# Small classes and a plain dict replace the namespace objects across the language-model tower kernel

A Trainium2 kernel in raw Bass, reviewed for correctness before it was run.

## The reference

~~~python
import numpy as np
import jax
import jax.numpy as jnp
def _softmax(x, axis=-1):
    return jax.nn.softmax(x, axis=axis)
def _gelu(x):
    return jax.nn.gelu(x, approximate=True)
def _silu(x):
    return jax.nn.silu(x)
def _sigmoid(x):
    return jax.nn.sigmoid(x)
def _layernorm(x, axis=-1, eps=1e-05):
    m = jnp.mean(x, axis=axis, keepdims=True)
    v = jnp.var(x, axis=axis, keepdims=True)
    return (x - m) / jnp.sqrt(v + eps)
def _scatter_add(tgt, idx, src, axis=0):
    return tgt.at[idx].add(src)
def _segment_sum(src, seg, n):
    return jax.ops.segment_sum(src, seg, n)
kernel_name = 'mk_lm_tower_d1_tok_ids1024_r4_715298'
def setup_inputs(seed: int=0):
    np.random.seed(seed)
    _w = jnp.asarray
    def _rec_inputs():
        import jax
        import jax.numpy as jnp
        _rk = jax.random.key(seed)
        x = jax.random.randint(jax.random.fold_in(_rk, 1), (16, 1024), 0, 15000, jnp.int32)
        fside_BS_expr_values = 4.61189 + 3.33308 * jax.random.normal(jax.random.fold_in(_rk, 21), (16, 1024), jnp.float32)
        return (x, fside_BS_expr_values)
    x, fside_BS_expr_values = _rec_inputs()
    def _L0_tok_setup():
        import jax, jax.numpy as jnp
        import numpy as np
        B, S, H, HID, V, NSPEC = (8, 1024, 256, 128, 15000, 5)
        EPS = 1e-12
        SLOPE = 0.01
        def _leaky(x):
            return jnp.where(x >= 0, x, SLOPE * x)
        key = jax.random.key(seed)
        ks = jax.random.split(key, 12)
        gene_ids = jax.random.randint(ks[0], (B, S), 0, V)
        cont = jax.random.uniform(ks[1], (B, S), jnp.float32, 0.0, 10.0)
        spec_mask = jax.random.uniform(ks[2], (B, S)) < 0.05
        spec_vals = -jax.random.randint(ks[3], (B, S), 1, NSPEC + 1).astype(jnp.float32)
        expr_values = jnp.where(spec_mask, spec_vals, cont)
        gene_emb = jax.random.normal(ks[4], (V, H), jnp.float32) * 0.02
        W1 = jax.random.normal(ks[5], (HID,), jnp.float32) * 0.5
        b1 = jax.random.normal(ks[6], (HID,), jnp.float32) * 0.1
        W2 = jax.random.normal(ks[7], (HID, H), jnp.float32) * 0.05
        b2 = jax.random.normal(ks[8], (H,), jnp.float32) * 0.1
        special_emb = jax.random.normal(ks[9], (NSPEC, HID), jnp.float32) * 0.02
        special_emb = special_emb.at[2].set(0.0)
        pos_emb = jax.random.normal(ks[10], (S, H), jnp.float32) * 0.02
        gamma = jnp.ones((H,), jnp.float32)
        beta = jnp.zeros((H,), jnp.float32)
        return dict(gene_ids=gene_ids, expr_values=expr_values, gene_emb=gene_emb, W1=W1, b1=b1, W2=W2, b2=b2, special_emb=special_emb, pos_emb=pos_emb, gamma=gamma, beta=beta)
    _L0_tok_all = _L0_tok_setup()
    _L0_tok_in = {k: v for k, v in _L0_tok_all.items() if k in ('gene_emb', 'W1', 'b1', 'W2', 'b2', 'special_emb', 'pos_emb', 'gamma', 'beta')}
    del _L0_tok_all
    def _L0_attn_setup():
        import jax, jax.numpy as jnp
        import numpy as np
        TWO_PI = 6.283185307179586
        key = jax.random.key(seed)
        k1, k2, k3, k4, k5, k6 = jax.random.split(key, 6)
        B, T, D = (2, 2048, 256)
        x = jax.random.normal(k1, (B, T, D), dtype=jnp.float32)
        s = 1.0 / np.sqrt(D)
        Wk = jax.random.uniform(k2, (D, D), jnp.float32, -s, s)
        Wv = jax.random.uniform(k3, (D, D), jnp.float32, -s, s)
        Wo = jax.random.uniform(k4, (D, D), jnp.float32, -s, s)
        freqs = jax.random.uniform(k5, (D,), jnp.float32, 0.0, TWO_PI)
        return {'x': x, 'Wk': Wk, 'Wv': Wv, 'Wo': Wo, 'freqs': freqs}
    _L0_attn_all = _L0_attn_setup()
    _L0_attn_in = {k: v for k, v in _L0_attn_all.items() if k in ('Wk', 'Wv', 'Wo', 'freqs')}
    del _L0_attn_all
    def _L0_ffn_setup():
        import jax, jax.numpy as jnp
        import numpy as np
        BLOCK = 32
        W_BITS = 4
        ACT_BITS = 16
        def act_qdq(x):
            qmax = 2.0 ** (ACT_BITS - 1) - 1.0
            scale = jnp.maximum(jnp.max(jnp.abs(x)) / qmax, 1e-12)
            return jnp.clip(jnp.round(x / scale), -qmax - 1.0, qmax) * scale
        def fixed_qdq_u16(x):
            scale = 1.0 / 65536.0
            return jnp.clip(jnp.round(x / scale), 0.0, 65535.0) * scale
        def lpbq_dequant(w):
            O, I = w.shape
            qmax = 2.0 ** (W_BITS - 1) - 1.0
            wb = w.reshape(O, I // BLOCK, BLOCK)
            s = jnp.maximum(jnp.max(jnp.abs(wb), axis=-1, keepdims=True) / qmax, 1e-12)
            wq = jnp.clip(jnp.round(wb / s), -qmax - 1.0, qmax) * s
            return wq.reshape(O, I)
        key = jax.random.key(seed)
        k1, k2, k3, k4 = jax.random.split(key, 4)
        B, S, H, I = (2, 1024, 256, 768)
        x = jax.random.normal(k1, (B, S, H), jnp.float32)
        w_gate = jax.random.normal(k2, (I, H), jnp.float32) * 0.02
        w_up = jax.random.normal(k3, (I, H), jnp.float32) * 0.02
        w_down = jax.random.normal(k4, (H, I), jnp.float32) * 0.02
        return {'x': x, 'w_gate': w_gate, 'w_up': w_up, 'w_down': w_down}
    _L0_ffn_all = _L0_ffn_setup()
    _L0_ffn_in = {k: v for k, v in _L0_ffn_all.items() if k in ('w_gate', 'w_up', 'w_down')}
    del _L0_ffn_all
    return {'x': x, 'fside_BS_expr_values': fside_BS_expr_values, 'L0_tok_gene_emb': _L0_tok_in['gene_emb'], 'L0_tok_W1': _L0_tok_in['W1'], 'L0_tok_b1': _L0_tok_in['b1'], 'L0_tok_W2': _L0_tok_in['W2'], 'L0_tok_b2': _L0_tok_in['b2'], 'L0_tok_special_emb': _L0_tok_in['special_emb'], 'L0_tok_pos_emb': _L0_tok_in['pos_emb'], 'L0_tok_gamma': _L0_tok_in['gamma'], 'L0_tok_beta': _L0_tok_in['beta'], 'L0_attn_Wk': _L0_attn_in['Wk'], 'L0_attn_Wv': _L0_attn_in['Wv'], 'L0_attn_Wo': _L0_attn_in['Wo'], 'L0_attn_freqs': _L0_attn_in['freqs'], 'L0_ffn_w_gate': _L0_ffn_in['w_gate'], 'L0_ffn_w_up': _L0_ffn_in['w_up'], 'L0_ffn_w_down': _L0_ffn_in['w_down']}
def reference(x, fside_BS_expr_values, L0_tok_gene_emb, L0_tok_W1, L0_tok_b1, L0_tok_W2, L0_tok_b2, L0_tok_special_emb, L0_tok_pos_emb, L0_tok_gamma, L0_tok_beta, L0_attn_Wk, L0_attn_Wv, L0_attn_Wo, L0_attn_freqs, L0_ffn_w_gate, L0_ffn_w_up, L0_ffn_w_down):
    import jax
    import jax.numpy as jnp
    def _L0_tok_ref(gene_ids, expr_values, gene_emb, W1, b1, W2, b2, special_emb, pos_emb, gamma, beta):
        import jax, jax.numpy as jnp
        import numpy as np
        B, S, H, HID, V, NSPEC = (8, 1024, 256, 128, 15000, 5)
        EPS = 1e-12
        SLOPE = 0.01
        def _leaky(x):
            return jnp.where(x >= 0, x, SLOPE * x)
        x = expr_values
        special = x < 0
        mapped = jnp.clip(-(x.astype(jnp.int32) + 1), 0, NSPEC - 1)
        spec_e = special_emb[mapped]
        cont_e = _leaky(x[..., None] * W1 + b1)
        h = jnp.where(special[..., None], spec_e, cont_e)
        expr_e = _leaky(h) @ W2 + b2
        emb = gene_emb[gene_ids] + expr_e + pos_emb[None, :, :]
        mu = jnp.mean(emb, axis=-1, keepdims=True)
        var = jnp.mean(jnp.square(emb - mu), axis=-1, keepdims=True)
        out = (emb - mu) * jax.lax.rsqrt(var + EPS) * gamma + beta
        return out
    def _L0_attn_ref(x, Wk, Wv, Wo, freqs):
        import jax, jax.numpy as jnp
        import numpy as np
        TWO_PI = 6.283185307179586
        B, T, C = x.shape
        k_real = x @ Wk.T
        v_real = x @ Wv.T
        v = v_real.astype(jnp.complex64)
        t = jnp.arange(T, dtype=jnp.float32)
        rotors = jnp.exp(1j * (t[:, None] * freqs[None, :])).astype(jnp.complex64)
        memory_trace = jnp.cumsum(v * rotors[None, :, :], axis=1)
        retrieved = jnp.real(memory_trace * jnp.conj(rotors)[None, :, :])
        return retrieved @ Wo.T
    def _L0_ffn_ref(x, w_gate, w_up, w_down):
        import jax, jax.numpy as jnp
        import numpy as np
        BLOCK = 32
        W_BITS = 4
        ACT_BITS = 16
        def act_qdq(x):
            qmax = 2.0 ** (ACT_BITS - 1) - 1.0
            scale = jnp.maximum(jnp.max(jnp.abs(x)) / qmax, 1e-12)
            return jnp.clip(jnp.round(x / scale), -qmax - 1.0, qmax) * scale
        def fixed_qdq_u16(x):
            scale = 1.0 / 65536.0
            return jnp.clip(jnp.round(x / scale), 0.0, 65535.0) * scale
        def lpbq_dequant(w):
            O, I = w.shape
            qmax = 2.0 ** (W_BITS - 1) - 1.0
            wb = w.reshape(O, I // BLOCK, BLOCK)
            s = jnp.maximum(jnp.max(jnp.abs(wb), axis=-1, keepdims=True) / qmax, 1e-12)
            wq = jnp.clip(jnp.round(wb / s), -qmax - 1.0, qmax) * s
            return wq.reshape(O, I)
        x = act_qdq(x)
        up = act_qdq(x @ lpbq_dequant(w_up).T)
        gate = act_qdq(x @ lpbq_dequant(w_gate).T)
        sig = fixed_qdq_u16(jax.nn.sigmoid(gate))
        gate = act_qdq(gate * sig)
        o = act_qdq(gate * up)
        return o @ lpbq_dequant(w_down).T
    h = _L0_tok_ref(x, fside_BS_expr_values, L0_tok_gene_emb, L0_tok_W1, L0_tok_b1, L0_tok_W2, L0_tok_b2, L0_tok_special_emb, L0_tok_pos_emb, L0_tok_gamma, L0_tok_beta)
    h = h + _L0_attn_ref(_layernorm(h, axis=-1), L0_attn_Wk, L0_attn_Wv, L0_attn_Wo, L0_attn_freqs)
    h = h + _L0_ffn_ref(_layernorm(h, axis=-1), L0_ffn_w_gate, L0_ffn_w_up, L0_ffn_w_down)
    return h
_drawn_inputs = setup_inputs
def setup_inputs(seed=0):
    import zlib
    import numpy as np
    out = dict(_drawn_inputs(seed))
    spreads = {'L0_tok_gamma': (1.0, 0.2), 'L0_tok_beta': (0.0, 0.1)}
    factors = {'L0_tok_special_emb': 4.471,
     'L0_ffn_w_gate': 8.0,
     'L0_ffn_w_up': 8.0,
     'L0_ffn_w_down': 8.0}
    for name, (base, spread) in spreads.items():
        noise = np.random.default_rng([zlib.crc32(name.encode()), seed]).standard_normal(out[name].shape)
        drawn = base * np.exp(spread * noise) if base else spread * noise
        out[name] = jnp.asarray(drawn.astype(out[name].dtype))
    for name, factor in factors.items():
        out[name] = (out[name] * factor).astype(out[name].dtype)
    return out
~~~

## The kernel before

This version passed the check below.

Parts that the change does not touch are left out, as marked.

~~~python
from contextlib import ExitStack
from types import SimpleNamespace
import numpy as np
import concourse.bass as bass
from concourse import mybir
ACT = mybir.ActivationFunctionType
ALU = mybir.AluOpType
AX_X = mybir.AxisListType.X
F32, F16, BF16 = mybir.dt.float32, mybir.dt.float16, mybir.dt.bfloat16
I32, I16, U16 = mybir.dt.int32, mybir.dt.int16, mybir.dt.uint16
RMAX = bass.bass_isa.ReduceOp.max
P = 128
B, T, H, HID, INNER = 16, 1024, 256, 128, 768
NSPEC = 5
N = B * T
CH = 512
TPC = CH // P
NC = N // CH
KH = H // P
KI = INNER // P
PAIR = 2
UNITS = KI // PAIR
UW = PAIR * CH
BLOCK = 32
NB = KH * KI * P // BLOCK
WW = KH * KI * P
PARTS = 3
VROWS = PARTS * PARTS + PARTS
EROWS = PARTS * NSPEC
QMAX = 32767.0
SLOPE = 0.01
MAGIC = 12582912.0
WTOP = 16384.0
TWO_PI = 2 * np.pi
PI_A = 6.28125
PI_B = float(np.floor((TWO_PI - PI_A) * 2**20) / 2**20)
PI_C = float(np.float32(TWO_PI - PI_A - PI_B))
PI_LOW = 3.1415925
def wait(eng, sem, value):
    if isinstance(value, int) and value <= 0:
        return
    eng.wait_ge(sem, value)
def chunk(j, k, offset, unroll):
    at = k - offset
    c = unroll * j + at
    if isinstance(c, int) and not 0 <= c < NC:
        return None
    return SimpleNamespace(c=c, half=(unroll // 2) * j + at // 2, s2=at % 2, s4=at % 4)
def run_steps(eng, step, offsets, unroll, first, last):
    total = NC + max(offsets)
    def go(j, k):
        chunks = [chunk(j, k, o, unroll) for o in offsets]
        if any(x is not None for x in chunks):
            step(*chunks)
    for s in range(first * unroll):
        go(s // unroll, s % unroll)
    with eng.Fori(first, last) as j:
        for k in range(unroll):
            go(j, k)
    for s in range(last * unroll, total):
        go(s // unroll, s % unroll)
def prepare(nc, io, w, dram):
    with ExitStack() as ctx:
        def sb(name, shape, dt):
            return ctx.enter_context(nc.sbuf_tensor(name, shape, dt))
        def sem(name):
            return ctx.enter_context(nc.semaphore(name))
        expr = sb("expr", [P, P], F32)
        rest = sb("rest", [P, P], F32)
        below = sb("below", [P, NSPEC + 1, P], F32)
        xpart = sb("xpart", [P, PARTS, P], BF16)
        keep = sb("keep", [P, P], BF16)
        onehot = sb("onehot", [P, NSPEC, P], BF16)
        wrow = sb("wrow", [VROWS, HID], F32)
        wpart = sb("wpart", [VROWS, PARTS, HID], BF16)
        spec = sb("spec", [HID, NSPEC], F32)
        leaky = sb("leaky", [HID, NSPEC], F32)
# ... lines 78 to 96 left out
        psG = ctx.enter_context(nc.psum_tensor("psG", [P, 512], F32))
        psX = [ctx.enter_context(nc.psum_tensor(f"psX{i}", [P, 2048], F16)) for i in range(2)]
# ... lines 99 to 106 left out
        def _(dve):
            count = [0]
            def link(ins, name=None):
                count[0] += 1
                ins.then_inc(dve_step, 1)
# ... lines 112 to 120 left out
            link(dve.memset(w.erow[:, :], 0.0), "cleared")
            dve.wait_ge(expr_in, 16)
            link(dve.tensor_scalar(rest[:, :], expr[:, :], 0.0, None, ALU.max))
            for i in range(PARTS):
# ... lines 125 to 147 left out
            mark["parts"] = count[0]
            dve.wait_ge(table_in, 16)
            for i in range(T // P):
                link(dve.tensor_tensor(w.pos[:, i, :], w.pos[:, i, :], b2[:, :], ALU.add))
# ... lines 152 to 163 left out
            for m in range(3):
                if m == 0:
                    dve.wait_ge(wnat_in, 16 * 3)
                link(dve.tensor_reduce(wmax[:, :], wnat[m][:, :, :], AX_X, ALU.max, apply_absolute_value=True))
                link(dve.tensor_reduce(wtop[:, :], wmax[:, :], AX_X, ALU.max), f"wtop{m}")
                link(dve.tensor_scalar(wscale[:, :], wmax[:, :], 1.0 / 7.0, 1e-12, ALU.mult, ALU.max))
                link(dve.reciprocal(winv[:, :], wscale[:, :]))
                link(dve.tensor_tensor(wq[:, :, :], wnat[m][:, :, :],
                                       winv[:, :].unsqueeze(2).to_broadcast([P, NB, BLOCK]), ALU.mult))
                link(dve.tensor_scalar(wq[:, :, :], wq[:, :, :], MAGIC, MAGIC, ALU.add, ALU.subtract))
                link(dve.tensor_scalar(wq[:, :, :], wq[:, :, :], 7.0, -8.0, ALU.min, ALU.max))
                link(dve.tensor_tensor(wq[:, :, :], wq[:, :, :],
                                       wscale[:, :].unsqueeze(2).to_broadcast([P, NB, BLOCK]), ALU.mult))
                dve.wait_ge(wall_ready, m + 1)
                link(dve.tensor_scalar(wpow[:, :].bitcast(I32), wall[:, :].bitcast(I32), 0x7F800000, None,
                                       ALU.bitwise_and))
                link(dve.tensor_scalar(wpow[:, :], wpow[:, :], 2.0**-40, None, ALU.max))
                link(dve.reciprocal(wfac[:, :], wpow[:, :]))
                link(dve.tensor_scalar(wfac[:, :], wfac[:, :], WTOP, None, ALU.mult))
                link(dve.tensor_scalar(w.unscale[:, m:m + 1], wpow[:, :], 1.0 / WTOP, None, ALU.mult))
                flat = wq[:, :, :].rearrange("p b i -> p (b i)")
                link(dve.tensor_scalar(flat, flat, wfac[:, 0:1], None, ALU.mult))
                link(dve.tensor_copy(whalf[m][:, 0, :], flat))
                link(dve.tensor_tensor(whalf[m][:, 1, :], flat, whalf[m][:, 0, :], ALU.subtract), f"w{m}")
        @block.sync
        def _(sp):
            sp.dma_start(expr[:, :], io.expr).then_inc(expr_in, 16)
            for dst, src in ((wrow[:, :], io.w1_rows), (spec[:, :], io.special_t), (w.w2[:, :], io.w2),
                             (freq[:, :], io.freqs), (b2[:, :], io.b2), (w.gamma[:, :], io.gamma),
                             (w.beta[:, :], io.beta), (w.wv[:, :, :], io.wv_t), (w.wo[:, :, :], io.wo_t)):
                sp.dma_start(dst, src).then_inc(small_in, 16)
            sp.dma_start(w.pos[:, :, :], io.pos).then_inc(table_in, 16)
            sp.dma_start(wnat[0][:, :, :], io.w_gate).then_inc(wnat_in, 16)
            sp.dma_start(wnat[1][:, :, :], io.w_up).then_inc(wnat_in, 16)
            sp.dma_start(wnat[2][:, :, :], io.w_down).then_inc(wnat_in, 16)
            sp.wait_ge(dve_step, mark["rows"])
            for r in range(VROWS):
                src = xpart[:, r // PARTS, :] if r < PARTS * PARTS else keep[:, :]
                sp.dma_start(dram.rows[r].rearrange("(p f) -> p f", p=P), src).then_inc(rows_out, 16)
            for r in range(PARTS):
                sp.dma_start(dram.rows[VROWS + r * NSPEC:VROWS + (r + 1) * NSPEC].rearrange("s (p f) -> p s f", p=P),
                             onehot[:, :, :]).then_inc(rows_out, 16)
            sp.wait_ge(dve_step, mark["parts"])
            for j in range(PARTS):
                last = VROWS - PARTS + j + 1
                sp.dma_start(w.vrow[j:last:PARTS, :], wpart[j:last:PARTS, j, :]).then_inc(parts_out, 16)
                sp.dma_start(w.erow[NSPEC * j:NSPEC * (j + 1), :], gpart[:, j, :]).then_inc(parts_out, 16)
            sp.wait_ge(rows_out, 16 * (VROWS + PARTS))
            sp.wait_ge(parts_out, 16 * 2 * PARTS)
        @block.gpsimd
# ... lines 214 to 236 left out
        def _(pe):
            pe.wait_ge(dve_step, mark["leaky"])
            pe.matmul(psG[0:NSPEC, 0:H], leaky[:, :], w.w2[:, :], start=True, stop=True).then_inc(spec_done, 1)
            pe.wait_ge(ident_ready, 2)
            for m in range(3):
# ... lines 242 to 254 left out
def attend(nc, io, w, dram):
    with ExitStack() as ctx:
        def sb(name, shape, dt=F32):
            return ctx.enter_context(nc.sbuf_tensor(name, shape, dt))
        def psum(name, cols):
            return ctx.enter_context(nc.psum_tensor(name, [P, cols], F32))
        def sem(name):
            return ctx.enter_context(nc.semaphore(name))
        ids = sb("ids", [P, 2, TPC], I32)
        vrows = sb("vrows", [P, 2, CH], BF16)
        erows = sb("erows", [P, 2, CH], BF16)
        gene = sb("gene", [P, 2, TPC, H])
        pre = sb("pre", [P, 2, CH])
        hid = sb("hid", [P, 2, CH])
        h0 = sb("h0", [P, 4, TPC, H])
        x1 = sb("x1", [P, TPC, H])
        x1t = sb("x1t", [P, KH, CH])
        spun = sb("spun", [P, 2, KH, CH])
        memory = sb("memory", [P, 2, 2, KH, CH])
        back_re = sb("back_re", [P, KH, CH])
        back_im = sb("back_im", [P, KH, CH])
        read = sb("read", [P, 2, KH, CH])
        h1 = sb("h1", [P, 2, TPC, H])
        x2 = sb("x2", [P, TPC, H])
        x2t = sb("x2t", [P, 2, KH, CH])
        chunk_max = sb("chunk_max", [P, 1])
        ps_pre, ps_turn = psum("ps_pre", CH), psum("ps_turn", CH)
        ps_emb, ps_out, ps_v = psum("ps_emb", TPC * H), psum("ps_out", TPC * H), psum("ps_v", KH * CH)
        def norm_buffers(name):
            return SimpleNamespace(
                stats=sb(f"{name}_stats", [P, TPC, 6]), mv=sb(f"{name}_mv", [P, TPC, 2]), sd=sb(f"{name}_sd", [P, TPC]),
                inv=sb(f"{name}_inv", [P, TPC]), shift=sb(f"{name}_shift", [P, TPC]),
                stats_done=sem(f"{name}_stats_done"), mv_done=sem(f"{name}_mv_done"), sd_done=sem(f"{name}_sd_done"),
                inv_done=sem(f"{name}_inv_done"), shift_done=sem(f"{name}_shift_done"), out_done=sem(f"{name}_out_done"))
        ln_emb, ln_attn, ln_ffn = norm_buffers("ln_emb"), norm_buffers("ln_attn"), norm_buffers("ln_ffn")
        rows_in = [sem(f"rows_in{i}") for i in range(2)]
        gathered = [sem(f"gathered{i}") for i in range(2)]
        h1_stored = [sem(f"h1_stored{i}") for i in range(2)]
        x2_stored = [sem(f"x2_stored{i}") for i in range(2)]
        pad_zero, pool_turn, gene_pos = sem("pad_zero"), sem("pool_turn"), sem("gene_pos")
        dve_turn, pre_out = sem("dve_turn"), sem("pre_out")
        pre_done, hid_done, emb_done, sum_done = sem("pre_done"), sem("hid_done"), sem("emb_done"), sem("sum_done")
        gamma_done, h0_done = sem("gamma_done"), sem("h0_done")
        x1_turned, x1t_done, v_done = sem("x1_turned"), sem("x1t_done"), sem("v_done")
        spun_done, scan_done = sem("spun_done"), sem("scan_done")
        re_done, im_done, read_done = sem("re_done"), sem("im_done"), sem("read_done")
        out_done, h1_done = sem("out_done"), sem("h1_done")
        x2_turned, x2t_done, max_done, largest_done = sem("x2_turned"), sem("x2t_done"), sem("max_done"), sem("largest_done")
        OFFSETS = (0, 1, 2, 3, 4)
        UNROLL, FIRST, LAST = 4, 2, NC // 4
        block = ctx.enter_context(nc.Block())
        @block.sync
        def _(sp):
            sp.wait_ge(pad_zero, 2)
            def step(g, a, b, c, d):
                if g:
                    wait(sp, emb_done, g.c - 1)
                    wait(sp, gathered[g.s2], 16 * TPC * g.half)
                    sp.dma_start(ids[:, g.s2, :], io.ids[g.c]).then_inc(rows_in[g.s2], 16)
                    sp.dma_start(vrows[0:VROWS, g.s2, :], dram.rows[0:VROWS, bass.ds(g.c * CH, CH)])\
                      .then_inc(rows_in[g.s2], 16)
                    sp.dma_start(erows[0:EROWS, g.s2, :], dram.rows[VROWS:VROWS + EROWS, bass.ds(g.c * CH, CH)])\
                      .then_inc(rows_in[g.s2], 16)
                if d:
                    sp.wait_ge(h1_done, d.c + 1)
                    sp.dma_start(dram.h1[d.c], h1[:, d.s2, :, :]).then_inc(h1_stored[d.s2], 16)
                    sp.wait_ge(x2t_done, KH * (d.c + 1))
                    sp.dma_start(dram.x2t[d.c], x2t[:, d.s2, :, :]).then_inc(x2_stored[d.s2], 16)
            run_steps(sp, step, OFFSETS, UNROLL, FIRST, LAST)
            for i in range(2):
                sp.wait_ge(h1_stored[i], 16 * NC // 2)
                sp.wait_ge(x2_stored[i], 16 * NC // 2)
        @block.gpsimd
        def _(pool):
            pool.memset(vrows[:, :, :], 0.0).then_inc(pad_zero, 1)
            pool.memset(erows[:, :, :], 0.0).then_inc(pad_zero, 1)
            def step(g, a, b, c, d):
                if g:
                    wait(pool, rows_in[g.s2], 16 * 3 * (g.half + 1))
                    wait(pool, sum_done, g.c - 1)
                    pool.sem_inc(pool_turn, 1)
                    for i in range(TPC):
                        pool.indirect_dma_start(gene[:, g.s2, i, :], None, io.gene_emb,
                                                bass.IndirectOffsetOnAxis(ap=ids[:, g.s2, i:i + 1], axis=0))\
                            .then_inc(gathered[g.s2], 16)
                if a:
                    pool.wait_ge(gathered[a.s2], 16 * TPC * (a.half + 1))
                    pool.tensor_tensor(gene[:, a.s2, :, :], gene[:, a.s2, :, :],
                                       w.pos[:, TPC * a.s2:TPC * (a.s2 + 1), :], ALU.add).then_inc(gene_pos, 1)
                if c:
                    pool.wait_ge(scan_done, 4 * (c.c + 1))
                    wait(pool, read_done, c.c)
                    pool.tensor_tensor(back_im[:, :, :], memory[:, c.s2, 1, :, :],
                                       w.sin[:, :, CH * c.s2:CH * (c.s2 + 1)], ALU.mult).then_inc(im_done, 1)
                if a:
                    pool.wait_ge(gamma_done, a.c + 1)
                    pool.tensor_tensor(h0[:, a.s4, :, :], h0[:, a.s4, :, :],
                                       w.beta[:, :].unsqueeze(1).to_broadcast([P, TPC, H]), ALU.add)\
                        .then_inc(h0_done, 1)
                if c:
                    pool.wait_ge(re_done, c.c + 1)
                    pool.wait_ge(im_done, c.c + 1)
                    wait(pool, out_done, c.c - 1)
                    pool.tensor_tensor(read[:, c.s2, :, :], back_re[:, :, :], back_im[:, :, :], ALU.add)\
                        .then_inc(read_done, 1)
            run_steps(pool, step, OFFSETS, UNROLL, FIRST, LAST)
        @block.scalar
        def _(act):
            def deviation(ln, x, eps):
                act.wait_ge(ln.mv_done, TPC * (x.c + 1))
                wait(act, ln.inv_done, x.c)
                act.activation(ln.sd[:, :], ln.mv[:, :, 1], ACT.Sqrt, bias=w.eps[:, eps:eps + 1])\
                   .then_inc(ln.sd_done, 1)
            def normalise(ln, x, dst, src):
                act.wait_ge(ln.shift_done, x.c + 1)
                for i in range(TPC):
                    act.activation(dst[:, i, :], src[:, i, :], ACT.Identity, bias=ln.shift[:, i:i + 1],
                                   scale=ln.inv[:, i:i + 1]).then_inc(ln.out_done, 1)
            def step(g, a, b, c, d):
                if g:
# ... lines 375 to 386 left out
                if d:
                    wait(act, x2_stored[d.s2], 16 * d.half)
                    wait(act, max_done, d.c - 1)
                    for h in range(KH):
                        act.wait_ge(x2_turned, KH * d.c + h + 1)
                        act.activation(x2t[:, d.s2, h, :], ps_turn[:, :], ACT.Copy).then_inc(x2t_done, 1)
                if b:
                    deviation(ln_attn, b, 1)
# ... lines 395 to 402 left out
        def _(pe):
            def turn(src, ln, x, h, done):
                pe.wait_ge(ln.out_done, TPC * (x.c + 1))
                for i in range(TPC):
                    mm = pe.transpose(ps_turn[:, i * P:(i + 1) * P], src[:, i, h * P:(h + 1) * P], w.ident[:, :])
                mm.then_inc(done, 1)
            def step(g, a, b, c, d):
                if d:
                    pe.wait_ge(read_done, d.c + 1)
                    wait(pe, h1_done, d.c)
                    for i in range(TPC):
                        for h in range(KH):
                            mm = pe.matmul(ps_out[:, i * H:(i + 1) * H], read[:, d.s2, h, i * P:(i + 1) * P],
                                           w.wo[:, h, :], start=(h == 0), stop=(h == KH - 1))
                    mm.then_inc(out_done, 1)
                if a:
                    pe.wait_ge(hid_done, a.c + 1)
# ... lines 420 to 426 left out
                if g:
                    pe.wait_ge(rows_in[g.s2], 16 * 3 * (g.half + 1))
                    wait(pe, pre_out, g.c)
                    pe.matmul(ps_pre[:, :], w.vrow[:, :], vrows[:, g.s2, :], start=True, stop=True)\
                      .then_inc(pre_done, 1)
                if d:
                    wait(pe, x1t_done, min(KH * (d.c + 2), KH * NC) if isinstance(d.c, int) else KH * (d.c + 2))
                    for h in range(KH):
                        wait(pe, x2t_done, KH * d.c + h)
# ... lines 436 to 450 left out
        def _(dve):
            def moments(ln, x, src):
                for i in range(TPC):
                    dve.bn_stats(ln.stats[:, i, :], src[:, i, :]).then_inc(ln.stats_done, 1)
                wait(dve, ln.sd_done, x.c)
                dve.wait_ge(ln.stats_done, TPC * (x.c + 1))
                dve.sem_inc(dve_turn, 1)
                for i in range(TPC):
                    dve.bn_aggr(ln.mv[:, i, :], ln.stats[:, i, :]).then_inc(ln.mv_done, 1)
            def inverse(ln, x):
                dve.wait_ge(ln.sd_done, x.c + 1)
                wait(dve, ln.out_done, TPC * x.c)
                dve.reciprocal(ln.inv[:, :], ln.sd[:, :]).then_inc(ln.inv_done, 1)
                dve.wait_ge(ln.inv_done, x.c + 1)
                dve.scalar_tensor_tensor(out=ln.shift[:, :], in0=ln.mv[:, :, 0], scalar=-1.0, in1=ln.inv[:, :],
                                         op0=ALU.mult, op1=ALU.mult).then_inc(ln.shift_done, 1)
            def step(g, a, b, c, d):
                if d:
                    dve.wait_ge(out_done, d.c + 1)
                    wait(dve, h1_stored[d.s2], 16 * d.half)
                    dve.tensor_tensor(h1[:, d.s2, :, :], ps_out[:, :].rearrange("p (i h) -> p i h", h=H),
                                      h0[:, d.s4, :, :], ALU.add).then_inc(h1_done, 1)
                    dve.wait_ge(h1_done, d.c + 1)
                    moments(ln_ffn, d, h1[:, d.s2, :, :])
                if a:
                    dve.wait_ge(emb_done, a.c + 1)
                    dve.wait_ge(gene_pos, a.c + 1)
                    dve.tensor_tensor(h0[:, a.s4, :, :], ps_emb[:, :].rearrange("p (i h) -> p i h", h=H),
                                      gene[:, a.s2, :, :], ALU.add).then_inc(sum_done, 1)
                    dve.wait_ge(sum_done, a.c + 1)
                    moments(ln_emb, a, h0[:, a.s4, :, :])
# ... lines 482 to 509 left out
                if a:
                    dve.wait_ge(ln_emb.out_done, TPC * (a.c + 1))
                    dve.tensor_tensor(h0[:, a.s4, :, :], h0[:, a.s4, :, :],
                                      w.gamma[:, :].unsqueeze(1).to_broadcast([P, TPC, H]), ALU.mult)\
# ... lines 514 to 528 left out
def scales(nc, w, name, column, to_real, outs):
    scale, inverse, products = outs
    with ExitStack() as ctx:
        def sem(what):
            return ctx.enter_context(nc.semaphore(f"{name}_{what}"))
        every = ctx.enter_context(nc.sbuf_tensor(f"{name}_every", [P, 1], F32))
# ... lines 535 to 557 left out
X_SCALE, X_INV = 0, 1
G_REAL, G_SCALE, G_INV = 2, 3, 4
U_REAL, U_SCALE, U_INV = 5, 6, 7
A_REAL, A_SCALE, A_INV = 8, 9, 10
O_REAL, O_SCALE, O_INV = 11, 12, 13
D_REAL = 14
NFACTOR = 15
# ... lines 565 to 574 left out
def gate_up(nc, w, dram, xhi, xlo):
    with ExitStack() as ctx:
        def sb(name, shape, dt=F32):
            return ctx.enter_context(nc.sbuf_tensor(name, shape, dt))
        def sem(name):
            return ctx.enter_context(nc.semaphore(name))
# ... lines 581 to 584 left out
        ps = [ctx.enter_context(nc.psum_tensor(f"gu_ps{i}", [P, UW], F32)) for i in range(UNITS)]
# ... lines 586 to 590 left out
        OFFSETS, UNROLL, FIRST, LAST = (0, 1), 2, 2, NC // 2
        block = ctx.enter_context(nc.Block())
        @block.sync
        def _(sp):
            def step(q, m):
                if q:
                    wait(sp, int_done, q.c - 1)
                    sp.dma_start(xin[:, q.s2, :], dram.x2t[q.c]).then_inc(x_in[q.s2], 16)
                if m:
                    for u in range(UNITS):
                        sp.wait_ge(up_out, UNITS * m.c + u + 1)
                        sp.dma_start(dram.up[m.c, u], up[:, u, :]).then_inc(up_stored[u], 16)
            run_steps(sp, step, OFFSETS, UNROLL, FIRST, LAST)
            for u in range(UNITS):
                sp.wait_ge(up_stored[u], 16 * NC)
        @block.scalar
        def _(act):
            def step(q, m):
                if q:
                    act.wait_ge(x_in[q.s2], 16 * (q.half + 1))
                    wait(act, lo_done, q.c - 1)
                    act.activation(xint[:, q.s2, :], xin[:, q.s2, :], ACT.Copy,
                                   scale=w.factor[:, X_INV:X_INV + 1]).then_inc(int_done, 1)
                if m:
                    for u in range(UNITS):
                        act.wait_ge(mm_done, 2 * UNITS * m.c + UNITS + u + 1)
                        wait(act, up_stored[u], 16 * m.c)
                        wait(act, up_max, UNITS * (m.c - 1) + u + 1)
                        act.activation(up[:, u, :], ps[u][:, :], ACT.Copy).then_inc(up_out, 1)
            run_steps(act, step, OFFSETS, UNROLL, FIRST, LAST)
        @block.tensor
# ... lines 622 to 633 left out
        def _(dve):
            def step(q, m):
                if q:
                    where = bass.ds(q.c * (KH * CH), KH * CH)
                    dve.wait_ge(int_done, q.c + 1)
                    dve.tensor_scalar(xhi[:, where], xint[:, q.s2, :], 1.0, None, ALU.mult).then_inc(hi_done, 1)
                    dve.wait_ge(hi_done, q.c + 1)
                    dve.tensor_tensor(xlo[:, where], xint[:, q.s2, :], xhi[:, where], ALU.subtract)\
                       .then_inc(lo_done, 1)
                if m:
# ... lines 644 to 654 left out
                    for n in range(2):
                        dve.wait_ge(largest_done, 2 * m.c + n) if not isinstance(m.c, int) or m.c + n else None
                        dve.tensor_reduce(w.recent[:, n:n + 1], unit_max[:, UNITS * n:UNITS * (n + 1)], AX_X, ALU.max)\
                           .then_inc(largest_done, 1)
# ... lines 659 to 663 left out
def gated_max(nc, w, dram, xhi, xlo):
    with ExitStack() as ctx:
        def sb(name, shape, dt=F32):
            return ctx.enter_context(nc.sbuf_tensor(name, shape, dt))
        def sem(name):
            return ctx.enter_context(nc.semaphore(name))
# ... lines 670 to 674 left out
        ps = [ctx.enter_context(nc.psum_tensor(f"gm_ps{i}", [P, UW], F32)) for i in range(UNITS)]
# ... lines 676 to 678 left out
        OFFSETS, UNROLL, FIRST, LAST = (0,), 2, 1, NC // 2
# ... lines 680 to 718 left out
def hidden(nc, w, dram, xhi, xlo):
    with ExitStack() as ctx:
        def sb(name, shape, dt=F32):
            return ctx.enter_context(nc.sbuf_tensor(name, shape, dt))
        def sem(name):
            return ctx.enter_context(nc.semaphore(name))
# ... lines 725 to 732 left out
        ps = [ctx.enter_context(nc.psum_tensor(f"hd_ps{i}", [P, UW], F32)) for i in range(UNITS)]
# ... lines 734 to 738 left out
        OFFSETS, UNROLL, FIRST, LAST = (0,), 2, 1, NC // 2
        block = ctx.enter_context(nc.Block())
        @block.sync
        def _(sp):
            def step(m):
                for u in range(UNITS):
                    wait(sp, upq_done, UNITS * (m.c - 1) + u + 1)
                    sp.dma_start(up[:, u, :], dram.up[m.c, u]).then_inc(up_in[u], 16)
            run_steps(sp, step, OFFSETS, UNROLL, FIRST, LAST)
        @block.tensor
# ... lines 749 to 772 left out
        def _(pool):
            def step(m):
                for u in range(UNITS):
                    pool.wait_ge(prod_done, UNITS * m.c + u + 1)
                    pool.sem_inc(w.pool_turn, 1)
                    pool.dma_start(dram.prod[m.c, u], prod[:, u, :]).then_inc(stored[u], 16)
            run_steps(pool, step, OFFSETS, UNROLL, FIRST, LAST)
            for u in range(UNITS):
                pool.wait_ge(stored[u], 16 * NC)
        @block.vector
        def _(dve):
            def step(m):
                for u in range(UNITS):
# ... lines 786 to 793 left out
                    wait(dve, stored[u], 16 * m.c)
                    dve.tensor_tensor(prod[:, u, :], gated[:, u, :], upq[:, u, :], ALU.mult).then_inc(prod_done, 1)
                    dve.wait_ge(prod_done, UNITS * m.c + u + 1)
                    dve.tensor_reduce(unit_max[:, u:u + 1], prod[:, u, :], AX_X, ALU.max,
# ... lines 798 to 805 left out
def down(nc, w, dram, out):
    with ExitStack() as ctx:
        def sb(name, shape, dt=F32):
            return ctx.enter_context(nc.sbuf_tensor(name, shape, dt))
        def sem(name):
            return ctx.enter_context(nc.semaphore(name))
# ... lines 812 to 816 left out
        ps = [ctx.enter_context(nc.psum_tensor(f"dn_ps{i}", [P, TPC * H], F32)) for i in range(2)]
# ... lines 818 to 821 left out
        OFFSETS, UNROLL, FIRST, LAST = (0, 1), 2, 2, NC // 2
        block = ctx.enter_context(nc.Block())
        @block.sync
        def _(sp):
            def step(q, m):
                if q:
                    wait(sp, int_done, q.c - 1)
                    sp.dma_start(prod[:, q.s2, :, :], dram.prod[q.c].rearrange("u p t -> p u t"))\
                      .then_inc(prod_in[q.s2], 16)
                    wait(sp, out_stored[q.s2], 16 * q.half)
                    sp.dma_start(res[:, q.s2, :], dram.h1[q.c]).then_inc(res_in[q.s2], 16)
            run_steps(sp, step, OFFSETS, UNROLL, FIRST, LAST)
        @block.scalar
        def _(act):
            def step(q, m):
                if q:
                    act.wait_ge(prod_in[q.s2], 16 * (q.half + 1))
                    wait(act, lo_done, q.c - 1)
                    act.activation(oint[:, q.s2, :], prod[:, q.s2, :, :].rearrange("p u t -> p (u t)"), ACT.Copy,
# ... lines 841 to 846 left out
            for i in range(2):
                act.wait_ge(out_stored[i], 16 * NC // 2)
        @block.tensor
        def _(pe):
            def step(q, m):
                if m:
                    pe.wait_ge(lo_done, m.c + 1)
                    wait(pe, res_done, m.c - 1)
                    for i in range(TPC):
                        for k in range(KI):
                            hi, lo = (x[:, m.s2, k * CH + i * P:k * CH + (i + 1) * P] for x in (ohi, olo))
                            wa, wb = (w.ffn[2][:, part, k * H:(k + 1) * H] for part in range(2))
                            dst = ps[m.s2][:, i * H:(i + 1) * H]
                            pe.matmul(dst, hi, wa, start=(k == 0), stop=False)
                            pe.matmul(dst, hi, wb, start=False, stop=False)
                            mm = pe.matmul(dst, lo, wa, start=False, stop=(k == KI - 1))
                    mm.then_inc(mm_done, 1)
            run_steps(pe, step, OFFSETS, UNROLL, FIRST, LAST)
        @block.vector
        def _(dve):
            def step(q, m):
                if q:
                    dve.wait_ge(int_done, q.c + 1)
                    wait(dve, mm_done, q.c - 1)
                    dve.tensor_copy(ohi[:, q.s2, :], oint[:, q.s2, :]).then_inc(hi_done, 1)
                    dve.wait_ge(hi_done, q.c + 1)
                    dve.tensor_tensor(olo[:, q.s2, :], oint[:, q.s2, :], ohi[:, q.s2, :], ALU.subtract)\
                       .then_inc(lo_done, 1)
                if m:
                    dve.wait_ge(mm_done, m.c + 1)
                    dve.wait_ge(res_in[m.s2], 16 * (m.half + 1))
                    dve.scalar_tensor_tensor(out=res[:, m.s2, :], in0=ps[m.s2][:, :], scalar=w.factor[:, D_REAL:D_REAL + 1],
                                             in1=res[:, m.s2, :], op0=ALU.mult, op1=ALU.add).then_inc(res_done, 1)
            run_steps(dve, step, OFFSETS, UNROLL, FIRST, LAST)
def tower(nc, io, out):
    def scratch(name, shape, dt=F32):
        return nc.dram_tensor(name, shape, dt, kind="Internal").ap()
    dram = SimpleNamespace(
        rows=scratch("rows", [VROWS + EROWS, N], BF16),
        h1=scratch("h1_scratch", [NC, P, TPC * H]), x2t=scratch("x2t_scratch", [NC, P, KH * CH]),
        up=scratch("up_scratch", [NC, UNITS, P, UW]), prod=scratch("prod_scratch", [NC, UNITS, P, UW]))
    with ExitStack() as ctx:
        def sb(stack, name, shape, dt=F32):
            return stack.enter_context(nc.sbuf_tensor(name, shape, dt))
        w = SimpleNamespace()
        w.largest = sb(ctx, "largest", [P, 5])
        w.recent = sb(ctx, "recent", [P, 2])
        w.factor = sb(ctx, "factor", [P, NFACTOR])
        w.unscale = sb(ctx, "unscale", [P, 3])
        w.ffn = [sb(ctx, f"ffn{m}", [P, 2, WW], F16) for m in range(3)]
        w.kept = ctx.enter_context(nc.semaphore("kept"))
        w.pool_turn = ctx.enter_context(nc.semaphore("hd_pool_turn"))
        with ExitStack() as tables:
            w.eps = sb(tables, "eps", [P, 3])
            w.ones = sb(tables, "ones", [P, CH])
            w.ident = sb(tables, "ident", [P, P])
            w.vrow = sb(tables, "vrow", [P, HID], BF16)
            w.erow = sb(tables, "erow", [P, H], BF16)
            w.w2 = sb(tables, "w2", [HID, H])
            w.gamma, w.beta = sb(tables, "gamma", [P, H]), sb(tables, "beta", [P, H])
            w.wv, w.wo = sb(tables, "wv", [P, KH, H]), sb(tables, "wo", [P, KH, H])
            w.pos = sb(tables, "pos", [P, T // P, H])
            w.cos, w.sin = sb(tables, "cos", [P, KH, T]), sb(tables, "sin", [P, KH, T])
            prepare(nc, io, w, dram)
            attend(nc, io, w, dram)
        f, u = w.factor, w.unscale
        def col(x, n):
            return x[:, n:n + 1]
        scales(nc, w, "sx", 0, None, (X_SCALE, X_INV, [
            (G_REAL, col(f, X_SCALE), col(u, 0)), (U_REAL, col(f, X_SCALE), col(u, 1))]))
        with ExitStack() as ints:
            xhi, xlo = sb(ints, "xhi", [P, NC * KH * CH], F16), sb(ints, "xlo", [P, NC * KH * CH], F16)
            gate_up(nc, w, dram, xhi, xlo)
            scales(nc, w, "sg", 1, G_REAL, (G_SCALE, G_INV, []))
# ... lines 921 to 926 left out
def scales_gated(nc, w):
    with ExitStack() as ctx:
        done = ctx.enter_context(nc.semaphore("a_real_done"))
        with nc.Block() as block:
            @block.vector
            def _(dve):
                dve.tensor_scalar(w.factor[:, A_REAL:A_REAL + 1], w.factor[:, G_SCALE:G_SCALE + 1], 1.0 / 65536.0,
                                  None, ALU.mult).then_inc(done, 1)
                dve.wait_ge(done, 1)
    f = w.factor
    scales(nc, w, "sa", 3, A_REAL, (A_SCALE, A_INV, [
        (O_REAL, f[:, A_SCALE:A_SCALE + 1], f[:, U_SCALE:U_SCALE + 1])]))
def kernel(x, fside_BS_expr_values, L0_tok_gene_emb, L0_tok_W1, L0_tok_b1, L0_tok_W2, L0_tok_b2, L0_tok_special_emb,
# ... lines 940 to 945 left out
    def tiles_inside(a):
        a = np.asarray(a)
        return lay(a.reshape(-1, P, a.shape[1]).transpose(1, 0, 2))
    def on_all(a):
        return lay(np.broadcast_to(np.asarray(a), (P, H)))
    def blocks(a):
        return lay(tiles_inside(a).reshape(P, NB, BLOCK))
    arrays = {
        "ids": lay(np.asarray(x).reshape(NC, TPC, P).transpose(0, 2, 1)),
        "expr": lay(np.asarray(fside_BS_expr_values).reshape(P, P)),
        "gene_emb": lay(L0_tok_gene_emb),
        "w1_rows": lay(np.stack([np.asarray(L0_tok_W1)] * (PARTS * PARTS) + [np.asarray(L0_tok_b1)] * PARTS)),
        "w2": lay(L0_tok_W2),
        "b2": on_all(L0_tok_b2),
        "special_t": lay(np.asarray(L0_tok_special_emb).T),
        "pos": tiles_inside(L0_tok_pos_emb),
        "gamma": on_all(L0_tok_gamma),
        "beta": on_all(L0_tok_beta),
        "wv_t": tiles_inside(np.asarray(L0_attn_Wv).T),
        "wo_t": tiles_inside(np.asarray(L0_attn_Wo).T),
        "freqs": lay(np.asarray(L0_attn_freqs).reshape(KH, P).T),
        "w_gate": blocks(L0_ffn_w_gate),
        "w_up": blocks(L0_ffn_w_up),
        "w_down": blocks(L0_ffn_w_down),
    }
    nc = bacc.Bacc("TRN2", target_bir_lowering=False, num_devices=1)
    io = {name: nc.dram_tensor(f"in_{name}", a.shape, mybir.dt.from_np(a.dtype), kind="ExternalInput").ap()
          for name, a in arrays.items()}
    out = nc.dram_tensor("out", (N, H), F32, kind="ExternalOutput").ap()
    tower(nc, SimpleNamespace(**io), out)
    r = run_bass_kernel_spmd(nc, [{f"in_{name}": a for name, a in arrays.items()}], core_ids=[0])
    return r.results[0]["out"].reshape(B, T, H)
~~~

## The change

The refactor drops `SimpleNamespace` and gives each record its own type: `Chunk` for a pipeline position, `Norm` for one layer norm's buffers and semaphores, `Scratch` for the DRAM intermediates, and `Resident` for tensors that outlive a phase. The kernel inputs are passed as the dict that is built from `arrays` and are read as `io["name"]`. The emitted instructions, allocation order, tensor names and semaphore protocol are meant to stay exactly as before.

~~~diff
--- before.py
+++ after.py
@@ -1,6 +1,5 @@
 from contextlib import ExitStack
-from types import SimpleNamespace
 import numpy as np
 import concourse.bass as bass
 from concourse import mybir
 ACT = mybir.ActivationFunctionType
@@ -35,8 +34,29 @@
 PI_A = 6.28125
 PI_B = float(np.floor((TWO_PI - PI_A) * 2**20) / 2**20)
 PI_C = float(np.float32(TWO_PI - PI_A - PI_B))
 PI_LOW = 3.1415925
+class Chunk:
+    def __init__(self, c, half, s2, s4):
+        self.c, self.half, self.s2, self.s4 = c, half, s2, s4
+class Resident:
+    pass
+class Scratch:
+    def __init__(self, nc):
+        def tensor(name, shape, dt=F32):
+            return nc.dram_tensor(name, shape, dt, kind="Internal").ap()
+        self.rows = tensor("rows", [VROWS + EROWS, N], BF16)
+        self.h1 = tensor("h1_scratch", [NC, P, TPC * H])
+        self.x2t = tensor("x2t_scratch", [NC, P, KH * CH])
+        self.up = tensor("up_scratch", [NC, UNITS, P, UW])
+        self.prod = tensor("prod_scratch", [NC, UNITS, P, UW])
+class Norm:
+    def __init__(self, name, sb, sem):
+        self.stats = sb(f"{name}_stats", [P, TPC, 6])
+        self.mv = sb(f"{name}_mv", [P, TPC, 2])
+        self.sd, self.inv, self.shift = (sb(f"{name}_{x}", [P, TPC]) for x in ("sd", "inv", "shift"))
+        self.stats_done, self.mv_done, self.sd_done = (sem(f"{name}_{x}_done") for x in ("stats", "mv", "sd"))
+        self.inv_done, self.shift_done, self.out_done = (sem(f"{name}_{x}_done") for x in ("inv", "shift", "out"))
 def wait(eng, sem, value):
     if isinstance(value, int) and value <= 0:
         return
     eng.wait_ge(sem, value)
@@ -44,9 +64,9 @@
     at = k - offset
     c = unroll * j + at
     if isinstance(c, int) and not 0 <= c < NC:
         return None
-    return SimpleNamespace(c=c, half=(unroll // 2) * j + at // 2, s2=at % 2, s4=at % 4)
+    return Chunk(c, (unroll // 2) * j + at // 2, at % 2, at % 4)
 def run_steps(eng, step, offsets, unroll, first, last):
     total = NC + max(offsets)
     def go(j, k):
         chunks = [chunk(j, k, o, unroll) for o in offsets]
@@ -186,17 +206,17 @@
                 link(dve.tensor_copy(whalf[m][:, 0, :], flat))
                 link(dve.tensor_tensor(whalf[m][:, 1, :], flat, whalf[m][:, 0, :], ALU.subtract), f"w{m}")
         @block.sync
         def _(sp):
-            sp.dma_start(expr[:, :], io.expr).then_inc(expr_in, 16)
-            for dst, src in ((wrow[:, :], io.w1_rows), (spec[:, :], io.special_t), (w.w2[:, :], io.w2),
-                             (freq[:, :], io.freqs), (b2[:, :], io.b2), (w.gamma[:, :], io.gamma),
-                             (w.beta[:, :], io.beta), (w.wv[:, :, :], io.wv_t), (w.wo[:, :, :], io.wo_t)):
+            sp.dma_start(expr[:, :], io["expr"]).then_inc(expr_in, 16)
+            for dst, src in ((wrow[:, :], io["w1_rows"]), (spec[:, :], io["special_t"]), (w.w2[:, :], io["w2"]),
+                             (freq[:, :], io["freqs"]), (b2[:, :], io["b2"]), (w.gamma[:, :], io["gamma"]),
+                             (w.beta[:, :], io["beta"]), (w.wv[:, :, :], io["wv_t"]), (w.wo[:, :, :], io["wo_t"])):
                 sp.dma_start(dst, src).then_inc(small_in, 16)
-            sp.dma_start(w.pos[:, :, :], io.pos).then_inc(table_in, 16)
-            sp.dma_start(wnat[0][:, :, :], io.w_gate).then_inc(wnat_in, 16)
-            sp.dma_start(wnat[1][:, :, :], io.w_up).then_inc(wnat_in, 16)
-            sp.dma_start(wnat[2][:, :, :], io.w_down).then_inc(wnat_in, 16)
+            sp.dma_start(w.pos[:, :, :], io["pos"]).then_inc(table_in, 16)
+            sp.dma_start(wnat[0][:, :, :], io["w_gate"]).then_inc(wnat_in, 16)
+            sp.dma_start(wnat[1][:, :, :], io["w_up"]).then_inc(wnat_in, 16)
+            sp.dma_start(wnat[2][:, :, :], io["w_down"]).then_inc(wnat_in, 16)
             sp.wait_ge(dve_step, mark["rows"])
             for r in range(VROWS):
                 src = xpart[:, r // PARTS, :] if r < PARTS * PARTS else keep[:, :]
                 sp.dma_start(dram.rows[r].rearrange("(p f) -> p f", p=P), src).then_inc(rows_out, 16)
@@ -279,15 +299,9 @@
         x2t = sb("x2t", [P, 2, KH, CH])
         chunk_max = sb("chunk_max", [P, 1])
         ps_pre, ps_turn = psum("ps_pre", CH), psum("ps_turn", CH)
         ps_emb, ps_out, ps_v = psum("ps_emb", TPC * H), psum("ps_out", TPC * H), psum("ps_v", KH * CH)
-        def norm_buffers(name):
-            return SimpleNamespace(
-                stats=sb(f"{name}_stats", [P, TPC, 6]), mv=sb(f"{name}_mv", [P, TPC, 2]), sd=sb(f"{name}_sd", [P, TPC]),
-                inv=sb(f"{name}_inv", [P, TPC]), shift=sb(f"{name}_shift", [P, TPC]),
-                stats_done=sem(f"{name}_stats_done"), mv_done=sem(f"{name}_mv_done"), sd_done=sem(f"{name}_sd_done"),
-                inv_done=sem(f"{name}_inv_done"), shift_done=sem(f"{name}_shift_done"), out_done=sem(f"{name}_out_done"))
-        ln_emb, ln_attn, ln_ffn = norm_buffers("ln_emb"), norm_buffers("ln_attn"), norm_buffers("ln_ffn")
+        ln_emb, ln_attn, ln_ffn = (Norm(name, sb, sem) for name in ("ln_emb", "ln_attn", "ln_ffn"))
         rows_in = [sem(f"rows_in{i}") for i in range(2)]
         gathered = [sem(f"gathered{i}") for i in range(2)]
         h1_stored = [sem(f"h1_stored{i}") for i in range(2)]
         x2_stored = [sem(f"x2_stored{i}") for i in range(2)]
@@ -309,9 +323,9 @@
             def step(g, a, b, c, d):
                 if g:
                     wait(sp, emb_done, g.c - 1)
                     wait(sp, gathered[g.s2], 16 * TPC * g.half)
-                    sp.dma_start(ids[:, g.s2, :], io.ids[g.c]).then_inc(rows_in[g.s2], 16)
+                    sp.dma_start(ids[:, g.s2, :], io["ids"][g.c]).then_inc(rows_in[g.s2], 16)
                     sp.dma_start(vrows[0:VROWS, g.s2, :], dram.rows[0:VROWS, bass.ds(g.c * CH, CH)])\
                       .then_inc(rows_in[g.s2], 16)
                     sp.dma_start(erows[0:EROWS, g.s2, :], dram.rows[VROWS:VROWS + EROWS, bass.ds(g.c * CH, CH)])\
                       .then_inc(rows_in[g.s2], 16)
@@ -333,9 +347,9 @@
                     wait(pool, rows_in[g.s2], 16 * 3 * (g.half + 1))
                     wait(pool, sum_done, g.c - 1)
                     pool.sem_inc(pool_turn, 1)
                     for i in range(TPC):
-                        pool.indirect_dma_start(gene[:, g.s2, i, :], None, io.gene_emb,
+                        pool.indirect_dma_start(gene[:, g.s2, i, :], None, io["gene_emb"],
                                                 bass.IndirectOffsetOnAxis(ap=ids[:, g.s2, i:i + 1], axis=0))\
                             .then_inc(gathered[g.s2], 16)
                 if a:
                     pool.wait_ge(gathered[a.s2], 16 * TPC * (a.half + 1))
@@ -878,18 +892,13 @@
                     dve.scalar_tensor_tensor(out=res[:, m.s2, :], in0=ps[m.s2][:, :], scalar=w.factor[:, D_REAL:D_REAL + 1],
                                              in1=res[:, m.s2, :], op0=ALU.mult, op1=ALU.add).then_inc(res_done, 1)
             run_steps(dve, step, OFFSETS, UNROLL, FIRST, LAST)
 def tower(nc, io, out):
-    def scratch(name, shape, dt=F32):
-        return nc.dram_tensor(name, shape, dt, kind="Internal").ap()
-    dram = SimpleNamespace(
-        rows=scratch("rows", [VROWS + EROWS, N], BF16),
-        h1=scratch("h1_scratch", [NC, P, TPC * H]), x2t=scratch("x2t_scratch", [NC, P, KH * CH]),
-        up=scratch("up_scratch", [NC, UNITS, P, UW]), prod=scratch("prod_scratch", [NC, UNITS, P, UW]))
+    dram = Scratch(nc)
     with ExitStack() as ctx:
         def sb(stack, name, shape, dt=F32):
             return stack.enter_context(nc.sbuf_tensor(name, shape, dt))
-        w = SimpleNamespace()
+        w = Resident()
         w.largest = sb(ctx, "largest", [P, 5])
         w.recent = sb(ctx, "recent", [P, 2])
         w.factor = sb(ctx, "factor", [P, NFACTOR])
         w.unscale = sb(ctx, "unscale", [P, 3])
@@ -971,7 +980,7 @@
     nc = bacc.Bacc("TRN2", target_bir_lowering=False, num_devices=1)
     io = {name: nc.dram_tensor(f"in_{name}", a.shape, mybir.dt.from_np(a.dtype), kind="ExternalInput").ap()
           for name, a in arrays.items()}
     out = nc.dram_tensor("out", (N, H), F32, kind="ExternalOutput").ap()
-    tower(nc, SimpleNamespace(**io), out)
+    tower(nc, io, out)
     r = run_bass_kernel_spmd(nc, [{f"in_{name}": a for name, a in arrays.items()}], core_ids=[0])
     return r.results[0]["out"].reshape(B, T, H)
~~~

## The check

The check is the build for the chip, then a run in the instruction-level simulator with its race detector on. The run must end, and the outputs must be finite and agree with the reference within bounds. The ways it can end:

A. it passes
B. a data race: two accesses to the same memory (SBUF, PSUM or DRAM) that nothing orders, a PSUM bank conflict among them
C. a semaphore race: a wait that different increments can meet, or an increment or clear that is not ordered with a wait and can change what the wait sees
D. deadlock or hang: instructions wait on each other for ever, whether the build finds the cycle, the simulator stops, or the run times out
E. NaN or inf turns up in an output or on the way
F. wrong values: finite, but they differ from the reference by more than the check allows
G. a read of memory that was never written or still holds another tile's data, or an access out of bounds
H. the build refuses the kernel: no space, an operand or instruction that the hardware rules do not allow, or a check of the builder such as low-precision accumulation
I. the chip stops the program with an error

## The review, before the run

The earlier version passed, so the question is whether any edited line alters the instruction stream, an address, a semaphore or a name lookup.

**Pipeline positions.** `chunk` now returns `Chunk(c, (unroll // 2) * j + at // 2, at % 2, at % 4)`, and the constructor takes `c, half, s2, s4` in that order.
- With `unroll` 4, `k` 0 and offset 1, `at` is -1. That gives `c = 4j-1`, `half = 2j-1`, `s2 = 1`, `s4 = 3`, as before.
- With offset 4, `at` is -4. That gives `c = 4j-4`, `half = 2j-2`, and both slots 0.
- A swap of `s2` and `s4` would be the dangerous slip, because `h0` is indexed by `s4` and `h1` by `s2`. The order is right.
- `if g:` depends on truthiness. `Chunk` defines neither `__bool__` nor `__len__`, so every instance is true, including chunk 0. The `None` return is kept.

**Layer-norm records.** `Norm` allocates `stats`, `mv`, then `sd`, `inv`, `shift`, then six semaphores in the old order.
- The shapes are `[P, TPC, 6]`, `[P, TPC, 2]` and `[P, TPC]`, as before.
- Each unpacking has three targets and three strings, and they line up by name: `stats/mv/sd` and `inv/shift/out`.
- `attend`'s `sb` defaults to F32 and enters its own `ExitStack`, so lifetimes are unchanged.
- The generators sit inside functions, so `name`, `sb` and `sem` resolve.
- Three distinct instances are made, so no semaphore is shared between norms.

**DRAM scratch.** `Scratch` creates `rows` in BF16 with `[27, 16384]`, then `h1`, `x2t`, `up` and `prod` in F32. Names, shapes and order match the old code. Every constant it uses is set at module level before any call. `nc` (parameter) and `NC` (constant, 32) are not confused.

**Resident tensors.** `Resident` is an empty class whose instances accept attributes. One instance is made, and its fields are set on it and not on the class.

**Inputs.** `arrays` has 16 keys. Fourteen are read in `prepare` and two in `attend` (`io["ids"]`, `io["gene_emb"]`). All 16 shown uses are converted and every key is spelled as in `arrays`. `tower(nc, io, out)` passes the dict itself.

**Semaphores.** No wait or increment is edited.
- `rows_in[s2]` receives 3 × 16 per use and is awaited at `16 * 3 * (g.half + 1)`.
- `gathered[s2]` gets 4 × 16 per use, against `16 * TPC * (a.half + 1)`.
- `h1_stored[i]` ends at 16 uses × 16 = 256, which equals `16 * NC // 2`.
- `attend` holds about 51 semaphores plus two outer ones, below the 256 on the core, of which some are reserved.

**Reuse in flight.** The guards still read the same fields: `wait(pool, sum_done, g.c - 1)` before `gene` is refilled, `wait(dve, h1_stored[d.s2], 16 * d.half)` before `h1`, and `wait(act, ln.inv_done, x.c)` before `sd`.

**Capacity.** PSUM in `attend` is 1 + 1 + 2 + 2 + 2 = 8 banks, full but unchanged. SBUF there is about 107 KB of work buffers plus roughly 54 KB resident per partition, under the roughly 208 KiB that the Trainium skill's "SBUF — State Buffer" page calls usable. The norms add only 176 bytes each before any padding.

**Uninitialised reads.** The pad memsets of `vrows` and `erows`, and `sp.wait_ge(pad_zero, 2)`, are untouched.

**Numerics.** No arithmetic line changes.

**Least trust.** The removed import deserves the least trust: an unshown line that still used `SimpleNamespace`, `io.x`, `norm_buffers` or `scratch` would stop the build. The hunk offsets are consistent (-1, +20, +14, +9), so omitted lines are unedited. All input keys are accounted for in visible lines, and the five former `SimpleNamespace` sites (chunk, norms, DRAM, `w`, `io`) are all converted. A leftover is unlikely.

Chances: A 96%, B 0.5%, C 0.5%, D 0.5%, E 0.2%, F 0.5%, G 0.3%, H 1.3%, I 0.2%.

Forecast: A.

## The result

The version passed the check.

## Why

The earlier version passed, so this one passes if the edited Python builds the same instruction stream from the same tensors and semaphores. The evidence for that is a line-by-line comparison plus the pass. No dump of the two instruction streams was compared (not run).

**Pipeline positions.** The pipelined loops index the buffers that alternate from chunk to chunk through the record that `chunk` returns. `Chunk(c, (unroll // 2) * j + at // 2, at % 2, at % 4)` is positional and matches `def __init__(self, c, half, s2, s4)`. For unroll 4, `k` 0, offset 1, `at` is -1, so `half` is 2j-1, `s2` is 1 and `s4` is 3, as the keyword form gave.

- Had `s2` and `s4` been exchanged, `h0[:, a.s4, :, :]` would have used two of its four slots. `gene[:, a.s2, :, :]` would have been indexed up to 3 with two slots.
- Had `half` and `c` been exchanged, `wait(pool, rows_in[g.s2], 16 * 3 * (g.half + 1))` would have asked for a count that the semaphore does not reach by then.

**Absent and present chunks.** `if any(x is not None for x in chunks)` and `if g:` need `None` for a missing chunk and a true value otherwise. `Chunk` has no `__bool__` or `__len__`, so chunk 0 is true. A `__len__`, or a `__bool__` based on `c`, could have dropped chunk 0. The shown code never compares two chunks by value, so losing the value equality of the old type changes nothing there.

**Layer-norm records.** Keyword arguments are evaluated from left to right, so the old code made `stats, mv, sd, inv, shift` and then the six semaphores. `Norm` does the same, and the generator is unpacked at once, ahead of `rows_in`. Names, shapes and allocation order therefore stay. Each unpacking pairs three targets with three strings in the same order. Exchanging two strings in the `inv`/`shift`/`out` line alone would have swapped only the semaphores' names. Exchanging the targets consistently would have been harmless too. Putting these fields on the class instead of the instance would have been serious: all three norms would then share the last one's buffers and counts.

**DRAM scratch.** `Scratch` makes `rows`, `h1`, `x2t`, `up`, `prod` in the old order, with `rows` in BF16 at 27 by 16384 and the rest in the default F32. Losing the `BF16` argument would have made `rows` F32, while `vrows`, `erows` and `xpart` remain BF16. Its readers and writers keep their semaphores: `sp.wait_ge(rows_out, 16 * (VROWS + PARTS))` still expects 15 transfers, and 12 plus 3 are issued.

**Inputs.** `arrays` has 16 keys. `prepare` reads 14 and `attend` reads `io["ids"]` and `io["gene_emb"]`; all spellings agree. One leftover `io.pos` would have stopped the build, because a dict has no such attribute.

**Waits and capacity.** No wait or increment is edited. `h1_stored[i]` gets 16 stores of 16, which is 256 and equals `16 * NC // 2`. PSUM in `attend` stays at eight banks.

**What the evidence does not settle.** Lines left out of the listing could not be read for stale names. The pass shows that no stale name stopped the build. It does not show how close the output errors came to their bounds, and it gives no timing.

## On a chip

The pass covers the simulator's model of ordering and arithmetic. No chip run is shown. `deviation` uses `ACT.Sqrt`, and the Trainium skill's "ScalarE: Activation LUTs" page gives sqrt a loose error budget and advises measuring it. The reciprocal of that result, `ln.inv`, is the scale that `normalise` applies, and the refactor leaves this exposure as it was.

## The review in hindsight

The forecast was right. Two steps decided it. One was matching the positional call of `Chunk` to its constructor with a negative `at`. The other was checking all 16 input keys against their uses. The review also named the right weak place, a stale name in an unshown line.

One inference is stronger than its ground: "The hunk offsets are consistent (-1, +20, +14, +9), so omitted lines are unedited." Consistent offsets show that the number of lines between hunks did not change. That the lines are unedited follows from their absence from the diff. For a rename, unedited is also the risky state, since an old line keeps the old name. The review says this in the sentence before and then leans on the count of the five shown `SimpleNamespace` sites.

It also did not mention that the old record type compared by value and the new one by identity. The shown code tests the records only by `is not None` and truthiness, so nothing shown depended on it.

## What to carry to other kernels

When a refactor of a hand-synchronised kernel touches only the Python records, check that tensor and semaphore creation keeps its order, names, shapes and dtypes. Match each positional constructor call to its parameters with one worked index, a negative one included. Check that an object tested with `if x:` stays true for index 0, that buffers and semaphores are held per instance, and that every use of a renamed access form was converted.
